# A change to a kernel

A Trainium2 kernel in raw Bass. Each change is traced through the code before it is run; then its result is given, and at the end why.

## The inputs

From the reference program:

~~~python
kernel_name = 'mk_gnn_preln_d2_gnn_r8_7b1fc5'
~~~

The reference program's inputs, by name, type and shape:

~~~text
x: float32 [6250, 96]
src: int32 [206250]
dst: int32 [206250]
edge_attr_96: float32 [206250, 96]
L0_gnn_W1: float32 [96, 192]
L0_gnn_b1: float32 [192]
L0_gnn_W2: float32 [192, 96]
L0_gnn_b2: float32 [96]
L0_gnn_eps: float32 [1]
L1_gnn_qW: float32 [96, 96]
L1_gnn_kW: float32 [96, 96]
L1_gnn_vW: float32 [96, 96]
~~~

## The kernel

This version passes the check below. Parts that the changes do not touch are left out, as marked.

~~~python
from contextlib import ExitStack
import numpy as np
import concourse.bass as bass
from concourse import mybir
from concourse.alu_op_type import AluOpType as ALU
F32 = mybir.dt.float32
F16 = mybir.dt.float16
BF16 = mybir.dt.bfloat16
I32 = mybir.dt.int32
ACT = mybir.ActivationFunctionType
AX = mybir.AxisListType
P = 128
N = 6250
D = 96
HID = 192
HEADS, DH = 4, 24
E = 206250
NT = -(-N // P)
NP = NT * P
TAIL = N - (NT - 1) * P
EP, EC = 110, 1875
BS = 15
EB = EC // BS
NB = EP * EB
HALO = (EB - 1) * BS + P - EC
DW = 2
NW = NP // DW
WB = -(-NW // P)
WT = P // DW
G = 8
NGT = WT // G
HG = 4
NH = WT // HG
CODE = DW * NT
CD = 32
NCW = NP // CD
CPT = P // CD
CK = 5
CWIN = 2 * CK * P
CW = 484
NC_ = -(-NP // CW)
CT = CW // 4
LASTW = NP - (NC_ - 1) * CW
LN_EPS = 1e-5
CLIP = 10.0
EXP_LO = float(np.exp(-10.0))
REST_LO = float(np.exp(-20.0))
GTILES = E // P
GREST = E - GTILES * P
NBATCH = -(-NT // 4)
NSTORE = -(-NBATCH // 2)
def build(nc, x, src, dst, attr, W1, b1, W2, b2, eps, qW, kW, vW, out):
    ctx = ExitStack()
    with ctx:
        def dram(name, shape, dt):
            return nc.dram_tensor(name, shape, dt).ap()
# ... lines 57 to 65 left out
        flag_i = ctx.enter_context(nc.sbuf_tensor("flag_i", [1, 1], I32))
        ident = ctx.enter_context(nc.sbuf_tensor("ident", [P, P], F32))
        ones = ctx.enter_context(nc.sbuf_tensor("ones", [P, P], F32))
        with ExitStack() as mid:
            hpart = mid.enter_context(nc.sbuf_tensor("hpart", [P, NT, 3, D], F16))
            codes = mid.enter_context(nc.sbuf_tensor("codes", [P, WB * P], F16))
            lanes = mid.enter_context(nc.sbuf_tensor("lanes", [P, WB * P], F16))
            coarse_i = mid.enter_context(nc.sbuf_tensor("coarse_i", [1, NCW], I32))
            vb = ctx.enter_context(nc.sbuf_tensor("vb", [P, NT, HEADS, 32], F32, side="right"))
            prelude(nc, x, src, dst, eps, h_d, xe_d, dstf_d, first_d, keys_d, hpart, codes, lanes, coarse_i, flag_i, ident,
                    ones, vb)
            kb = ctx.enter_context(nc.sbuf_tensor("kb", [P, NP], F32, side="right"))
# ... lines 78 to 80 left out
def tools(nc, ctx):
    def sb(name, shape, dt):
        return ctx.enter_context(nc.sbuf_tensor(name, shape, dt))
    def ps(name, shape, dt=F32):
        return ctx.enter_context(nc.psum_tensor(name, shape, dt))
    def sem(name):
        return ctx.enter_context(nc.semaphore(name))
    return sb, ps, sem
def linker(eng, done):
    n = [0]
    def link(ins):
        n[0] += 1
        ins.then_inc(done, 1)
        eng.wait_ge(done, n[0])
    return link
def prelude(nc, x, src, dst, eps, h_d, xe_d, dstf_d, first_d, keys_d, hpart, codes, lanes, coarse_i, flag_i, ident,
            ones, vb):
    ctx = ExitStack()
    with ctx:
        sb, ps, sem = tools(nc, ctx)
# ... lines 101 to 156 left out
        RG = 512 // (EB + 1)
# ... lines 158 to 187 left out
        def _(act):
# ... lines 189 to 200 left out
            act.dma_start(h_d.rearrange("(t p) f -> p t f", p=P), sq[:, :, :]).then_inc(x_out, 16)
            act.activation(hpart[:, :, 0, :], sq[:, :, :], ACT.Copy).then_inc(part_ready, 1)
            act.wait_ge(rest_ready, 1)
            act.activation(hpart[:, :, 1, :], xc[:, :, :], ACT.Copy).then_inc(part_ready, 1)
            for g in range(len(groups)):
                act.wait_ge(wt_ready, g + 1)
                cols = slice(4 * g * P, (4 * g + len(groups[g])) * P)
                act.activation(lanes[:, cols], wt[:, g % 2, 1, 0:len(groups[g]) * P], ACT.Copy).then_inc(lane_out, 1)
        @block.gpsimd
        def _(pool):
# ... lines 211 to 233 left out
        def _(pe):
# ... lines 235 to 252 left out
            for g, blocks in enumerate(groups):
# ... lines 254 to 257 left out
                for i in range(2):
                    for j in range(len(blocks)):
                        last = pe.transpose(wt[:, g % 2, i, j * P:(j + 1) * P], kf[:, g % 2, i, j, :], ident[:, :])
                last.then_inc(wt_ready, 1)
        @block.vector
        def _(dve):
# ... lines 264 to 285 left out
            for g, blocks in enumerate(rgroups):
                dve.wait_ge(rowp_ready, g + 1)
                n = len(blocks)
                blocks = slice(blocks[0], blocks[0] + n)
                rows = rowp[:, g % 2, 0:n * (EB + 1)].rearrange("p (b k) -> p b k", k=EB + 1)
                dve.tensor_copy(cnt[:, blocks], rows[:, :, EB])
                link(dve.tensor_tensor(less[:, blocks, :], rows[:, :, 0:EB],
                                       thr[:, blocks].unsqueeze(2).to_broadcast([P, n, EB]), ALU.is_lt))
                dve.tensor_reduce(first_c[:, blocks], less[:, blocks, :], axis=AX.X, op=ALU.add).then_inc(rowp_used, 1)
            dve.wait_ge(rowp_used, len(rgroups))
            link(dve.scalar_tensor_tensor(out=first[:, :], in0=cnt[:, :], scalar=float(EB), in1=first_c[:, :],
                                          op0=ALU.mult, op1=ALU.add))
# ... lines 298 to 338 left out
            def convert(g):
                n = len(groups[g])
                dve.wait_ge(krow_in[g], 16 * n)
                if g >= 2:
                    dve.wait_ge(wt_ready, g - 1)
                rows = krow[:, 4 * g:4 * g + n, :]
                dve.tensor_scalar(kpart[:, g % 2, 0, 0:n, :], rows, 7, None, ALU.logical_shift_right)
                link(dve.tensor_scalar(kpart[:, g % 2, 1, 0:n, :], rows, P - 1, None, ALU.bitwise_and))
                dve.tensor_tensor(kf[:, g % 2, 0, 0:n, :], kpart[:, g % 2, 0, 0:n, :],
                                  kbase[:, 4 * g:4 * g + n].unsqueeze(2).to_broadcast([P, n, P]), ALU.subtract)
                dve.tensor_copy(kf[:, g % 2, 1, 0:n, :], kpart[:, g % 2, 1, 0:n, :]).then_inc(kf_ready, 1)
            def clamp(g):
                m = len(groups[g])
                dve.wait_ge(wt_ready, g + 1)
                dve.tensor_scalar(codes[:, 4 * g * P:(4 * g + m) * P], wt[:, g % 2, 0, 0:m * P],
                                  1000.0, -1000.0, ALU.min, ALU.max).then_inc(code_out, 1)
            for g in range(len(groups)):
                convert(g)
                if g == 1:
                    dve.wait_ge(part_ready, 2)
                    dve.tensor_tensor(hpart[:, :, 2, :], xc[:, :, :], hpart[:, :, 1, :], ALU.subtract)
                if g >= 1:
                    clamp(g - 1)
            clamp(len(groups) - 1)
def graph(nc, src, dst, attr, W1, b1, W2, b2, qW, kW, vW, h_d, xe_d, aggr_d, dstf_d, count_d, xh_d, q_d, hpart, codes,
          lanes, coarse_i, flag_i, kb, vb, ident, ones):
    count_rows = count_d[0:NP * NP, :].rearrange("(r c) o -> r (c o)", c=NP)
    ctx = ExitStack()
    with ctx:
        sb, ps, sem = tools(nc, ctx)
        slab = sb("slab", [P, 2, NT, P], F16)
        rowsT = sb("rowsT", [P, 4, 8 * P], F32)
        sums = sb("sums", [P, 4, D], F32)
        attr_w = sb("attr_w", [P, 2, CPT, CK, D], F32)
# ... lines 373 to 399 left out
        cen = sb("cen", [P, D], F32)
        sq = sb("sq2", [P, D], F32)
        xh = sb("xh", [P, D], F32)
        mean = sb("mean2", [P, 1], F32)
        rstd = sb("rstd2", [P, 1], F32)
        h2T = sb("h2T", [D, P], F32)
        qt = sb("qt", [P, P], F32)
        lane_i = sb("lane_i", [P, 1], I32)
        lane = sb("lane", [P, 1], F32)
        g_src = sb("g_src", [P, 1], I32)
        g_dst = sb("g_dst", [P, 1], I32)
        g_part = sb("g_part", [P, 2], I32)
        g_rec = sb("g_rec", [P, 4], F32)
        g_attr = sb("g_attr", [P, D], F32)
        g_h = sb("g_h", [P, D], F32)
        g_keys = sb("g_keys", [P, 2, P], F32)
        g_eq = sb("g_eq", [P, 3, P], F32)
        g_low = sb("g_low", [P, P], F32)
        g_first = sb("g_first", [P, 2, P], F32)
        g_dup = sb("g_dup", [P, 2], F32)
        g_cnt = sb("g_cnt", [P, 1], F32)
        g_tmp = sb("g_tmp", [P, 4], F32)
        g_idx = sb("g_idx", [P, 4], I32)
        g_sum = sb("g_sum", [P, D], F32)
        carrier = sb("carrier", [P, 4], F32)
        grp = ps("grp", [P, 2, 512])
        acc = ps("acc", [P, 2, 512])
        tp = ps("tp", [P, 2, 512])
        pn = ps("pn", [P, 2, 512])
        base_ready, set_done, w_in, w_zero = (sem(n) for n in ("base_ready", "set_done", "w_in", "w_zero"))
        w_turned, spare_s = sem("w_turned"), sem("spare_s")
        attr_in, attr_done = [sem("attr_in0"), sem("attr_in1")], [sem("attr_done0"), sem("attr_done1")]
        dst_in, rel_ready, dst_ready = [sem("dst_in0"), sem("dst_in1")], sem("rel_ready"), sem("dst_ready")
        oh_ready, grp_ready, slab_part = sem("oh_ready"), sem("grp_ready"), sem("slab_part")
        tp_ready, tp_used, rows_ready = sem("tp_ready"), sem("tp_used"), sem("rows_ready")
        rows_out = [sem(f"rows_out{i}") for i in range(4)]
        sum_step, aggr_s, aggr_in = sem("sum_step"), sem("aggr_s"), sem("aggr_in")
        aT_p, aT_s, hid_p, hid_s, mlp_p, xe_in = (sem(n) for n in ("aT_p", "aT_s", "hid_p", "hid_s", "mlp_p", "xe_in"))
        x1_s, var_s, std_s, h2_s, xh_s, step_s = (sem(n) for n in ("x1_s", "var_s", "std_s", "h2_s", "xh_s", "step_s"))
        h2T_p, h2T_s, qkv_p, qkv_s, xh_out, q_out = (sem(n) for n in ("h2T_p", "h2T_s", "qkv_p", "qkv_s", "xh_out", "q_out"))
        g_zero_out, g_in, g_dve, g_idx_ready = sem("g_zero_out"), sem("g_in"), sem("g_dve"), sem("g_idx_ready")
        g_h_in, g_keys_in, g_keysT, g_m_ready, g_summed = sem("g_h_in"), sem("g_keys_in"), sem("g_keysT"), sem("g_m_ready"), sem("g_summed")
        g_padded, g_out, g_zeroed, g_low_ready = sem("g_padded"), sem("g_out"), sem("g_zeroed"), sem("g_low_ready")
        g_carrier, g_done = sem("g_carrier"), sem("g_done")
        block = ctx.enter_context(nc.Block())
        def late(eng, s, value):
            if not (isinstance(value, int) and value <= 0):
                eng.wait_ge(s, value)
        def rows_of(eng, j):
            return bass.ds(j * P if isinstance(j, int) else eng.snap(j * P), P)
        def all_tiles(eng, tile):
            tile(0, 0, True, False, False, False)
            tile(1, 1, True, True, False, False)
            tile(2, 0, True, True, True, False)
            tile(3, 1, True, True, True, True)
            tile(4, 0, True, True, True, True)
            tile(5, 1, True, True, True, True)
            with eng.Fori(0, (NT - 7) // 2) as i:
                tile(2 * i + 6, 0, True, True, True, True)
                tile(2 * i + 7, 1, True, True, True, True)
            tile(NT - 1, 0, True, True, True, True)
            tile(NT, 1, False, True, True, True)
            tile(NT + 1, 0, False, False, True, True)
            tile(NT + 2, 1, False, False, False, True)
        def tiles_of(batch):
            return range(4 * batch, min(4 * batch + 4, NT))
        turn_slots = [hg for hg in range(1, NH) if hg not in (5, 13)]
        assert len(turn_slots) == NBATCH
        def batch_at(hg):
            return turn_slots.index(hg) if hg in turn_slots else None
        @block.sync
        def _(sp):
            fast = sp.value_load(flag_i[0:1, 0:1], min_val=0, max_val=1)
            def load_xe(j):
                at = rows_of(sp, j)
                late(sp, x1_s, j)
                sp.dma_start(xe[:, :], xe_d[at, :]).then_inc(xe_in, 16)
            def store_node(j):
                at = rows_of(sp, j)
                sp.wait_ge(xh_s, j + 1)
                sp.wait_ge(qkv_s, 3 * j + 2)
                sp.dma_start(xh_d[at, :], xh[:, :]).then_inc(xh_out, 16)
                sp.dma_start(q_d[:, at], qt[:, :]).then_inc(q_out, 16)
            with sp.If(fast == 1):
                def tile(b, par, windows, turns, node, attend):
                    if windows:
                        firsts = [sp.value_load(coarse_i[0:1, bass.ds(b * CPT + w, 1)], min_val=0, max_val=E - CWIN)
                                  for w in range(CPT)]
                        late(sp, rel_ready, 2 * b - 2)
                        for h in range(2):
                            if h == 1 and attend and not (isinstance(b, int) and b == 3):
                                store_node(b - 4)
                            late(sp, attr_done[h], b)
                            for w, first in enumerate(firsts):
                                sp.dma_start(attr_w[:, h, w, :, :].rearrange("p k c -> p (k c)"),
                                             attr[bass.ds(first, CWIN), :].rearrange("(h p k) c -> h p (k c)", h=2, k=CK)[h]
                                             ).then_inc(attr_in[h], 16)
                            if h == 0:
                                for w, first in enumerate(firsts):
                                    sp.dma_start(dst_w[:, par, :, w, :],
                                                 dstf_d[bass.ds(first, CWIN)].rearrange("(h p k) -> p h k", h=2, k=CK)
                                                 ).then_inc(dst_in[par], 16)
                    if node:
                        load_xe(b - 2)
                    if attend and not windows:
                        store_node(b - 4)
                all_tiles(sp, tile)
                store_node(NT - 1)
            with sp.Else():
                sp.wait_ge(g_zeroed, 1)
                with sp.Fori(0, NT) as j:
                    for c in range(7):
                        sp.dma_start(count_rows[bass.ds(j * P, P), 7 * P * c:7 * P * (c + 1)], rowsT[:, 0, 0:7 * P]
                                     ).then_inc(g_zero_out, 16)
                    sp.dma_start(aggr_d[bass.ds(j * P, P), :], rowsT[:, 0, 0:D]).then_inc(g_zero_out, 16)
                sp.dma_start(count_d[NP * NP:NP * NP + NP, :].rearrange("(p c) o -> p (c o)", c=NT),
                             rowsT[:, 0, 0:NT]).then_inc(g_zero_out, 16)
                sp.dma_start(aggr_d[NP:NP + P, :], rowsT[:, 0, 0:D]).then_inc(g_zero_out, 16)
                sp.wait_ge(g_zero_out, 16 * (8 * NT + 2))
                def load(t, rows, at):
                    if not isinstance(t, int):
                        sp.wait_ge(g_out, t * 32)
                    with nc.allow_non_contiguous_dma(reason="ids one by one"):
                        sp.dma_start(g_src[0:rows, :], src[bass.ds(at, rows)].rearrange("(p c) -> p c", c=1)).then_inc(g_in, 16)
                        sp.dma_start(g_dst[0:rows, :], dst[bass.ds(at, rows)].rearrange("(p c) -> p c", c=1)).then_inc(g_in, 16)
                    sp.dma_start(g_attr[0:rows, :], attr[bass.ds(at, rows), :]).then_inc(g_in, 16)
                load(0, P, 0)
                with sp.Fori(1, GTILES) as t:
# ... lines 528 to 532 left out
                def node(j):
                    at = rows_of(sp, j)
                    late(sp, aT_p, j)
                    sp.dma_start(aggr[:, :], aggr_d[at, :]).then_inc(aggr_in, 16)
                    load_xe(j)
                    store_node(j)
# ... lines 539 to 544 left out
        def _(pool):
# ... lines 546 to 553 left out
            with pool.If(fast == 1):
                def tile(b, par, windows, turns, node, attend):
                    if windows:
                        pool.wait_ge(dst_in[par], 8 * CPT * (b - par) + 16 * CPT)
                        late(pool, dst_ready, 2 * b - 2)
                        for h in range(2):
                            pool.tensor_tensor(rel[:, par, h, :, :], dst_w[:, par, h, :, :],
                                               base[:, bass.ds(b * CPT, CPT)].unsqueeze(2).to_broadcast([P, CPT, CK]),
                                               ALU.subtract).then_inc(rel_ready, 1)
                    if node:
                        j = b - 2
                        pool.wait_ge(rows_ready, j + 1)
                        late(pool, aT_p, j)
                        pool.tensor_tensor(aggr[:, :], sums[:, 0, :], sums[:, 1, :], ALU.add).then_inc(sum_step, 1)
                        pool.wait_ge(sum_step, 2 * j + 1)
                        pool.tensor_tensor(aggr[:, :], aggr[:, :], sums[:, 2, :], ALU.add).then_inc(sum_step, 1)
                        pool.wait_ge(sum_step, 2 * j + 2)
                        pool.tensor_tensor(aggr[:, :], aggr[:, :], sums[:, 3, :], ALU.add).then_inc(aggr_s, 1)
# ... lines 572 to 598 left out
        def _(dve):
# ... lines 600 to 614 left out
            STEPS = 10
            def turn_weights():
                dve.wait_ge(w_in, 112)
                dve.tensor_scalar(wqk[:, 0, 2:4, :], wqk[:, 0, 2:4, :], -1.0, None, ALU.mult).then_inc(w_turned, 1)
            def stepper(j, done):
                n = [done]
                def step(ins):
                    n[0] += 1
                    ins.then_inc(step_s, 1)
                    dve.wait_ge(step_s, STEPS * j + n[0])
                return step, n
            def node_first(j):
                step, n = stepper(j, 0)
                dve.wait_ge(mlp_p, j + 1)
                dve.wait_ge(xe_in, 16 * j + 16)
                late(dve, xh_s, j)
                dve.tensor_tensor(x1[:, :], pn[:, 0, 0:D], xe[:, :], ALU.add).then_inc(x1_s, 1)
                dve.wait_ge(x1_s, j + 1)
                step(dve.tensor_reduce(mean[:, :], x1[:, :], axis=AX.X, op=ALU.add))
                step(dve.tensor_scalar(mean[:, :], mean[:, :], 1.0 / D, None, ALU.mult))
                step(dve.tensor_scalar(cen[:, :], x1[:, :], mean[:, 0:1], None, ALU.subtract))
                step(dve.tensor_tensor(sq[:, :], cen[:, :], cen[:, :], ALU.mult))
                step(dve.tensor_reduce(rstd[:, :], sq[:, :], axis=AX.X, op=ALU.add))
                dve.tensor_scalar(rstd[:, :], rstd[:, :], 1.0 / D, LN_EPS, ALU.mult, ALU.add).then_inc(var_s, 1)
                assert n[0] == 5
            def node_second(j):
                step, n = stepper(j, 5)
                dve.wait_ge(std_s, j + 1)
                step(dve.reciprocal(rstd[:, :], rstd[:, :]))
                dve.tensor_scalar(cen[:, :], cen[:, :], rstd[:, 0:1], 0.0, ALU.mult, ALU.max).then_inc(h2_s, 1)
                dve.wait_ge(h2_s, j + 1)
                late(dve, xh_out, 16 * j)
                dve.tensor_tensor(xh[:, :], x1[:, :], cen[:, :], ALU.add).then_inc(xh_s, 1)
                dve.nop().then_inc(step_s, STEPS - n[0])
            def node_qkv(j):
                at = rows_of(dve, j)
                dve.wait_ge(qkv_p, j + 1)
                dve.tensor_scalar(kb[:, at], pn[:, 0, P:2 * P], spare[:, 1:2], None, ALU.add).then_inc(qkv_s, 1)
                late(dve, q_out, 16 * j)
                dve.tensor_scalar(qt[:, :], pn[:, 0, 0:P], spare[:, 0:1], None, ALU.add).then_inc(qkv_s, 1)
                dve.tensor_copy(vb[:, bass.ds(j, 1), :, 0:DH],
                                pn[:, 0, 2 * P:2 * P + D].rearrange("p (t h d) -> p t h d", t=1, h=HEADS)
                                ).then_inc(qkv_s, 1)
            with dve.If(fast == 1):
                def finish(st, par):
                    dve.wait_ge(tp_ready, (st + 1) * NBATCH)
                    late(dve, aggr_s, st)
                    dve.tensor_copy(sums[:, :, :].rearrange("p a f -> p (a f)"), acc[:, par, 0:4 * D]
                                    ).then_inc(rows_ready, 1)
                def tile(b, par, windows, turns, node, attend):
                    for gi in range(NGT):
                        if windows:
                            g, s = b * NGT + gi, gi % 2
                            late(dve, grp_ready, 2 * g - 2)
                            cols = bass.ds(b * WT + gi * G, G)
                            code_2 = codes[:, cols].rearrange("p (g i) -> p g i", i=2)
                            lane_2 = lanes[:, cols].rearrange("p (g i) -> p g i", i=2)
                            dve.tensor_tensor(code_oh[:, s, :, :, :],
                                              iota_g[:, :, :].unsqueeze(1).to_broadcast([P, G // 2, CODE, 2]),
                                              code_2.unsqueeze(2).to_broadcast([P, G // 2, CODE, 2]), ALU.is_equal)
                            dve.tensor_tensor(lane_oh[:, s, :, :, :],
                                              place_g[:, :, :].unsqueeze(1).to_broadcast([P, G // 2, P, 2]),
                                              lane_2.unsqueeze(2).to_broadcast([P, G // 2, P, 2]),
                                              ALU.is_equal).then_inc(oh_ready, 1)
                            if gi % 4 == 0:
                                h = gi // 4
                                dve.wait_ge(rel_ready, 2 * b + h + 1)
                                late(dve, attr_done[h], b)
                                dve.tensor_tensor(dst_oh[:, h, :, :, :].rearrange("p w k d -> p (w k) d"),
                                                  seat[:, :].unsqueeze(1).to_broadcast([P, CPT * CK, CD]),
                                                  rel[:, par, h, :, :].rearrange("p w k -> p (w k)").unsqueeze(2)
                                                  .to_broadcast([P, CPT * CK, CD]), ALU.is_equal).then_inc(dst_ready, 1)
                            if isinstance(b, int) and b == 1 and gi == 0:
                                turn_weights()
                        if attend and gi == 0:
                            node_first(b - 3)
                        if node and gi == 1:
                            finish(b - 2, par)
                        if attend and gi == 2:
                            node_second(b - 3)
                        if attend and gi == 5:
                            node_qkv(b - 3)
                all_tiles(dve, tile)
            with dve.Else():
                turn_weights()
                dve.memset(g_low[:, :], 1.0).then_inc(g_low_ready, 1)
                dve.memset(g_src[:, :], 0)
                dve.memset(g_dst[:, :], 0)
                dve.memset(g_attr[:, :], 0.0)
                dve.memset(rowsT[:, 0, :], 0.0).then_inc(g_zeroed, 1)
                dve.wait_ge(g_zeroed, 1)
                dve.wait_ge(g_low_ready, 2)
                def work(t):
                    steps = [0]
                    def step(ins):
                        steps[0] += 1
                        ins.then_inc(g_dve, 1)
                        dve.wait_ge(g_dve, t * 25 + steps[0])
                    dve.wait_ge(g_in, (t + 1) * 48)
                    step(dve.tensor_copy(g_rec[:, 1:2], g_dst[:, :]))
                    step(dve.tensor_copy(g_rec[:, 2:3], g_src[:, :]))
                    step(dve.tensor_scalar(g_part[:, 0:1], g_src[:, :], 7, None, ALU.logical_shift_right))
                    step(dve.tensor_scalar(g_part[:, 1:2], g_src[:, :], P - 1, None, ALU.bitwise_and))
                    step(dve.scalar_tensor_tensor(out=g_rec[:, 0:1], in0=g_rec[:, 1:2], scalar=float(NT),
                                                  in1=g_part[:, 0:1], op0=ALU.mult, op1=ALU.add))
                    step(dve.tensor_copy(g_rec[:, 3:4], g_part[:, 1:2]))
                    step(dve.tensor_copy(g_keys[:, 0, :], g_rec[:, 1:2].to_broadcast([P, P])))
                    dve.tensor_copy(g_keys[:, 1, :], g_rec[:, 2:3].to_broadcast([P, P])).then_inc(g_keys_in, 1)
                    dve.tensor_copy(g_idx[:, 0:1], g_rec[:, 2:3]).then_inc(g_idx_ready, 1)
                    dve.wait_ge(g_keysT, t + 1)
                    step(dve.tensor_scalar(g_eq[:, 0, :], grp[:, 0, 0:P], g_rec[:, 1:2], None, ALU.is_equal))
                    step(dve.tensor_scalar(g_eq[:, 1, :], grp[:, 0, P:2 * P], g_rec[:, 2:3], None, ALU.is_equal))
                    step(dve.tensor_tensor(g_eq[:, 2, :], g_eq[:, 0, :], g_eq[:, 1, :], ALU.mult))
                    step(dve.tensor_reduce(g_cnt[:, :], g_eq[:, 2, :], axis=AX.X, op=ALU.add))
                    step(dve.tensor_tensor(g_first[:, 0, :], g_eq[:, 0, :], g_low[:, :], ALU.mult))
                    step(dve.tensor_tensor(g_first[:, 1, :], g_eq[:, 2, :], g_low[:, :], ALU.mult))
                    step(dve.tensor_reduce(g_dup[:, :], g_first[:, :, :], axis=AX.X, op=ALU.max))
# ... lines 732 to 749 left out
                def padding(t):
                    dve.wait_ge(g_out, t * 32)
                    dve.memset(g_attr[:, :], 0.0)
                    dve.memset(g_src[:, :], NP - 1)
                    dve.memset(g_dst[:, :], NP - 1).then_inc(g_padded, 1)
# ... lines 755 to 766 left out
        def _(act):
            fast = act.value_load(flag_i[0:1, 0:1], min_val=0, max_val=1)
            act.dma_start(w1[:, :], W1).then_inc(w_in, 16)
            act.dma_start(w2[:, :, :], W2.rearrange("(a p) n -> p a n", a=2)).then_inc(w_in, 16)
            with nc.allow_non_contiguous_dma(reason="192 numbers"):
                act.dma_start(b1c[:, :], b1.rearrange("(a p) -> p a", a=2)).then_inc(w_in, 16)
            act.dma_start(b2r[:, :], b2.rearrange("(a n) -> a n", a=1)).then_inc(w_in, 16)
            act.dma_start(wv[:, :], vW).then_inc(w_in, 16)
            act.wait_ge(w_zero, 1)
            for n, w in enumerate((qW, kW)):
                act.dma_start(wqk[:, n, :, 0:DH], w.rearrange("p (h d) -> p h d", h=HEADS)).then_inc(w_in, 16)
            act.wait_ge(spare_s, 2)
            def weights_in(b):
                if isinstance(b, int) and b == 2:
                    act.wait_ge(w_in, 112)
            def node_aT(j):
                act.wait_ge(aT_p, j + 1)
                act.activation(aT[:, :], pn[0:D, 0, 0:P], ACT.Copy).then_inc(aT_s, 1)
            def node_hidden(j):
                act.wait_ge(hid_p, j + 1)
                for a in range(2):
                    last = act.activation(hid[:, a, :], pn[0:D, 1, a * P:(a + 1) * P], ACT.Relu, bias=b1c[:, a:a + 1])
                last.then_inc(hid_s, 1)
            def node_std(j):
                act.wait_ge(var_s, j + 1)
                act.activation(rstd[:, :], rstd[:, :], ACT.Sqrt).then_inc(std_s, 1)
            def node_h2T(j):
                act.wait_ge(h2T_p, j + 1)
                act.activation(h2T[:, :], pn[0:D, 1, 0:P], ACT.Copy).then_inc(h2T_s, 1)
            with act.If(fast == 1):
                def rows(st, par, batch):
                    tiles = tiles_of(batch)
                    n = st * NBATCH + batch
                    store = batch // 2
                    buf = store % 4
                    half = batch % 2 * 4 * P
                    if batch % 2 == 0:
                        per_tile = len(range(buf, NSTORE, 4))
                        late(act, rows_out[buf], 16 * (per_tile * st + store // 4))
                    act.wait_ge(tp_ready, n + 1)
                    act.activation(rowsT[:, buf, half:half + len(tiles) * P], tp[:, (par + batch) % 2, 0:len(tiles) * P],
                                   ACT.Copy).then_inc(tp_used, 1)
                    if batch % 2 == 1 or batch == NBATCH - 1:
                        cols = slice(store * 8 * P, (4 * batch + len(tiles)) * P)
                        act.wait_ge(tp_used, n + 1)
                        act.dma_start(count_rows[bass.ds(st * P, P), cols], rowsT[:, buf, 0:cols.stop - cols.start]
                                      ).then_inc(rows_out[buf], 16)
                def tile(b, par, windows, turns, node, attend):
                    weights_in(b)
                    for hg in range(NH):
                        if windows:
                            act.wait_ge(grp_ready, b * NH + hg + 1)
                            act.activation(slab[:, par, :, hg * HG * DW:(hg + 1) * HG * DW].rearrange("p t (w d) -> p t w d", d=DW),
                                           grp[:, hg % 2, 0:HG * CODE].rearrange("p (w t d) -> p t w d", w=HG, d=DW),
                                           ACT.Copy).then_inc(slab_part, 1)
                        if turns and hg >= 1 and batch_at(hg - 1) is not None:
                            rows(b - 1, 1 - par, batch_at(hg - 1))
                        if turns and hg == NH - 1:
                            rows(b - 1, 1 - par, NBATCH - 1)
                        if attend:
                            if hg == 2:
                                node_std(b - 3)
                            elif hg == 7:
                                node_h2T(b - 3)
                        if node:
                            if hg == 11:
                                node_aT(b - 2)
                            elif hg == 12:
                                node_hidden(b - 2)
                all_tiles(act, tile)
                for buf in range(4):
                    act.wait_ge(rows_out[buf], 16 * NT * len(range(buf, NSTORE, 4)))
            with act.Else():
                weights_in(2)
                def node(j):
                    node_aT(j)
                    node_hidden(j)
                    node_std(j)
                    node_h2T(j)
                node(0)
                with act.Fori(1, NT) as j:
                    node(j)
        @block.tensor
        def _(pe):
            fast = pe.value_load(flag_i[0:1, 0:1], min_val=0, max_val=1)
            pe.wait_ge(set_done, 1)
            def weights_in(b):
                if isinstance(b, int) and b == 2:
                    pe.wait_ge(w_in, 112)
                    pe.wait_ge(w_turned, 1)
            def node_aT(j):
                late(pe, qkv_s, 3 * j)
                pe.transpose(pn[0:D, 0, 0:P], aggr[:, :], ident[:, :]).then_inc(aT_p, 1)
            def node_hidden(j):
                pe.wait_ge(aT_s, j + 1)
                for a in range(2):
                    last = pe.matmul(pn[0:D, 1, a * P:(a + 1) * P], w1[:, a * D:(a + 1) * D], aT[:, :], start=True, stop=True)
                last.then_inc(hid_p, 1)
            def node_mlp(j):
                pe.wait_ge(hid_s, j + 1)
                pe.matmul(pn[:, 0, 0:D], ones[0:1, :], b2r[:, :], start=True, stop=False)
                pe.matmul(pn[:, 0, 0:D], hid[:, 0, :], w2[:, 0, :], start=False, stop=False)
                pe.matmul(pn[:, 0, 0:D], hid[:, 1, :], w2[:, 1, :], start=False, stop=True).then_inc(mlp_p, 1)
            def node_h2T(j):
                pe.wait_ge(h2_s, j + 1)
                pe.transpose(pn[0:D, 1, 0:P], cen[:, :], ident[:, :]).then_inc(h2T_p, 1)
            def node_qkv(j):
                pe.wait_ge(h2T_s, j + 1)
                for n in range(2):
                    pe.matmul(pn[:, 0, n * P:(n + 1) * P], wqk[:, n, :, :].rearrange("p h r -> p (h r)"), h2T[:, :],
                              start=True, stop=True)
                pe.matmul(pn[:, 0, 2 * P:2 * P + D], h2T[:, :], wv[:, :], start=True, stop=True).then_inc(qkv_p, 1)
            with pe.If(fast == 1):
                def turn(st, par, batch):
                    n = st * NBATCH + batch
                    late(pe, tp_used, n - 1)
                    for j, t in enumerate(tiles_of(batch)):
                        pe.matmul(acc[:, par, 0:3 * D], slab[:, par, t, :],
                                  hpart[:, t, :, :].rearrange("p a f -> p (a f)"),
                                  start=(t == 0), stop=(t == NT - 1), skip_group_check=True)
                        last = pe.matmul(tp[:, (par + batch) % 2, j * P:(j + 1) * P], slab[:, par, t, :], ident16[:, :],
                                         start=True, stop=True)
                    last.then_inc(tp_ready, 1)
                def attrs(b, par, h):
                    pe.wait_ge(dst_ready, 2 * b + h + 1)
                    pe.wait_ge(attr_in[h], 16 * CPT * b + 16 * CPT)
                    if h == 0:
                        late(pe, rows_ready, b - 1)
                    for k in range(CK):
                        for w in range(CPT):
                            last = pe.matmul(acc[CD * w:CD * w + CD, par, 3 * D:4 * D], dst_oh[:, h, w, k, :],
                                             attr_w[:, h, w, k, :], start=(h == 0 and k == 0), stop=(h == 1 and k == CK - 1),
                                             skip_group_check=True)
                    last.then_inc(attr_done[h], 1)
                def tile(b, par, windows, turns, node, attend):
                    weights_in(b)
                    for hg in range(NH):
                        if windows:
                            s = hg // 2 % 2
                            if hg % 2 == 0:
                                pe.wait_ge(oh_ready, b * NGT + hg // 2 + 1)
                            late(pe, slab_part, b * NH + hg - 1)
                            for w in range(HG):
                                i = hg % 2 * HG + w
                                last = pe.matmul(grp[:, hg % 2, w * CODE:(w + 1) * CODE], lane_oh[:, s, i // 2, :, i % 2],
                                                 code_oh[:, s, i // 2, :, i % 2], start=True, stop=True)
                            last.then_inc(grp_ready, 1)
                            if hg == 5:
                                attrs(b, par, 0)
                        if turns and hg == 0:
                            attrs(b - 1, 1 - par, 1)
                        if turns and batch_at(hg) is not None:
                            if hg == 1:
                                pe.wait_ge(slab_part, b * NH)
                            turn(b - 1, 1 - par, batch_at(hg))
                        if attend:
                            if hg == 6:
                                node_h2T(b - 3)
                            elif hg == 8:
                                node_qkv(b - 3)
                        if node:
                            if hg == 10:
                                pe.wait_ge(aggr_s, b - 1)
                                node_aT(b - 2)
                            elif hg == 12:
                                node_hidden(b - 2)
                            elif hg == 13:
                                node_mlp(b - 2)
                all_tiles(pe, tile)
            with pe.Else():
                weights_in(2)
                def match(t):
                    pe.wait_ge(g_keys_in, t + 1)
                    for c in range(2):
                        last = pe.matmul(grp[:, 0, c * P:(c + 1) * P], g_keys[:, c, :], ident[:, :],
                                         start=True, stop=True)
                    last.then_inc(g_keysT, 1)
                    pe.wait_ge(g_m_ready, t + 1)
                    pe.matmul(acc[:, 0, 0:D], g_eq[:, 0, :], g_attr[:, :], start=True, stop=True).then_inc(g_summed, 1)
# ... lines 946 to 948 left out
                def node(j):
                    pe.wait_ge(aggr_in, 16 * j + 16)
                    node_aT(j)
                    node_hidden(j)
                    node_mlp(j)
                    node_h2T(j)
                    node_qkv(j)
# ... lines 956 to 958 left out
def attention(nc, count_d, xh_d, kb, q_d, vb, ident, out):
    ctx = ExitStack()
    LAG = 3
    C = 7
    assert NT % C == 0
    R = 4
    assert NT % R == 1
    CREDIT = R
    with ctx:
        sb, ps, sem = tools(nc, ctx)
# ... lines 969 to 985 left out
        tiny_set, acc_out, tq_ready, den_s, o_ready, o_out = (sem(n) for n in (
            "tiny_set", "acc_out", "tq_ready", "den_s", "o_ready", "o_out"))
        rows = count_d[0:NP * NP, :].rearrange("(r c) o -> r (c o)", c=NP)
        block = ctx.enter_context(nc.Block())
        def ring(t):
            return R if t == NT - 1 else t % R
        def counted(eng, c, t):
            eng.wait_ge(t_in[t % C], 16 * (NT // C) * c + 16 * (t // C + 1))
        def all_chunks(eng, chunk, end):
            assert NC_ % 2 == 1 and LASTW % 4 == 0
            chunk(0, 0, False, CW)
            with eng.Fori(0, (NC_ - 3) // 2) as i:
                chunk(2 * i + 1, 1, True, CW)
                chunk(2 * i + 2, 0, True, CW)
            chunk(NC_ - 2, 1, True, CW)
            chunk(NC_ - 1, 0, True, LASTW)
            end(NC_ - 1, 0, LASTW)
        @block.sync
        def _(sp):
            def chunk(c, par, after, wd):
                cols = bass.ds(c * CW if isinstance(c, int) else sp.snap(c * CW), wd)
                if after:
                    sp.wait_ge(sc_a, (c - 1) * NT)
                    sp.wait_ge(sc_b, (c - 1) * NT)
                sp.dma_start(qb[:, par, 0:wd], q_d[:, cols]).then_inc(q_in, 16)
                for t in [1, 0] + list(range(2, NT)):
                    n = c * NT + t
                    if t >= C or after and t > 0:
                        sp.wait_ge(w_a, n - C + 1)
                        sp.wait_ge(w_b, n - C + 1)
                    sp.dma_start(cnt[:, t % C, 0:wd], rows[t * P:(t + 1) * P, cols]).then_inc(t_in[t % C], 16)
                    if t == 3 * C:
                        if after:
                            store(c - 1, CT, CT)
                        sp.dma_start(xh[0:wd // 4, :, :], xh_d[cols, :].rearrange("(t p) f -> p t f", p=wd // 4)
                                     ).then_inc(xh_in, 16)
            def store(c, ct, last):
                sp.wait_ge(o_ready, c + 1)
                res3 = res[:, :, :, :].rearrange("p t h d -> p t (h d)")
                if last == ct:
                    sp.dma_start(out[bass.ds(c * CW, CW), :].rearrange("(t p) f -> p t f", p=CT),
                                 res3).then_inc(o_out, 16)
                    sp.wait_ge(o_out, 16 * (c + 1))
                else:
                    sp.dma_start(out[c * CW:c * CW + 3 * ct, :].rearrange("(t p) f -> p t f", p=ct),
                                 res3[0:ct, 0:3, :]).then_inc(o_out, 16)
                    sp.dma_start(out[c * CW + 3 * ct:N, :], res3[0:last, 3, :]).then_inc(o_out, 16)
                    sp.wait_ge(o_out, 16 * (c + 2))
            all_chunks(sp, chunk, lambda c, par, wd: store(c, wd // 4, N - c * CW - 3 * (wd // 4)))
        @block.tensor
        def _(pe):
            pe.nop().then_inc(pv_done, CREDIT)
            pe.nop().then_inc(tq_ready, 1)
            def scores(t, par, wd):
                banks = [sca[:, 0, 0:wd], sca[:, 1, 0:wd], scb[:, (par + t) % 2, 0, 0:wd], scb[:, (par + t) % 2, 1, 0:wd]]
                for q, bank in enumerate(banks):
                    last = pe.matmul(bank, kb[32 * q:32 * q + 32, t * P:(t + 1) * P],
                                     qb[32 * q:32 * q + 32, par, 0:wd], start=True, stop=True)
                    if q == 1:
                        last.then_inc(sc_a, 1)
                last.then_inc(sc_b, 1)
            def weigh(c, par, t, wd):
                n = c * NT + t
                pe.wait_ge(w_b, n + 1)
                pe.wait_ge(w_a, n + 1)
                for pair, w in ((1, wb), (0, wa)):
                    for h in range(2):
                        q = 2 * pair + h
                        last = pe.matmul(acc[32 * q:32 * q + 32, par, 0:wd], vb[:, t, q, :],
                                         w[:, ring(t), h, 0:wd], start=(t == 0), stop=(t == NT - 1))
                last.then_inc(pv_done, 1)
            def turn(c, par, ct):
                pe.wait_ge(acc_out, c + 1)
                for i in range(4):
                    last = pe.transpose(acc[0:ct, par, i * P:(i + 1) * P], accs[:, i * ct:(i + 1) * ct],
                                        ident[:, :])
                last.then_inc(tq_ready, 1)
            def chunk(c, par, after, wd):
                pe.wait_ge(q_in, 16 * (c + 1))
                for t in range(NT):
# ... lines 1066 to 1071 left out
                    if t >= LAG:
                        if t == LAG and after:
                            pe.wait_ge(den_s, 3 * c)
                        weigh(c, par, t - LAG, wd)
                    elif after:
                        weigh(c - 1, 1 - par, NT - LAG + t, CW)
                    if t == LAG + 2 and after:
                        turn(c - 1, 1 - par, CT)
            def end(c, par, wd):
                for t in range(NT - LAG, NT):
                    weigh(c, par, t, wd)
                turn(c, par, wd // 4)
# ... lines 1084 to 1086 left out
            def chunk(c, par, after, wd):
                for t in range(NT):
                    n, r = c * NT + t, ring(t)
                    act.wait_ge(sc_b, n + 1)
                    act.activation(scb[:, (par + t) % 2, 0, 0:wd], scb[:, (par + t) % 2, 0, 0:wd],
                                   ACT.Relu).then_inc(relu_0, 1)
                    act.wait_ge(relu_0, n + 1)
                    act.wait_ge(relu_1, n + 1)
                    act.activation(scb[:, (par + t) % 2, :, 0:wd], scb[:, (par + t) % 2, :, 0:wd],
                                   ACT.Exp, scale=-1.0).then_inc(exp_b, 1)
                    act.wait_ge(clip_a, n + 1)
                    act.activation(wa[:, r, :, 0:wd], wa[:, r, :, 0:wd], ACT.Exp).then_inc(exp_a, 1)
            all_chunks(act, chunk, lambda c, par, wd: None)
        @block.gpsimd
        def _(pool):
            pool.memset(tiny[:, :, 0:2, :], 1e-8).then_inc(tiny_set, 1)
            pool.memset(tiny[:, :, 2:4, :], 1e-8 * EXP_LO).then_inc(tiny_set, 1)
            def add(c, ct):
                pool.wait_ge(den_s, 3 * c + 6)
                pool.wait_ge(xh_in, 16 * (c + 1))
                pool.tensor_tensor(res[0:ct, :, :, :], res[0:ct, :, :, :],
                                   xh[0:ct, :, :].rearrange("p t (h d) -> p t h d", h=HEADS), ALU.add).then_inc(o_ready, 1)
            def chunk(c, par, after, wd):
                for t in range(NT):
                    n, r = c * NT + t, ring(t)
                    counted(pool, c, t)
                    pool.wait_ge(exp_a, n + 1)
                    pool.tensor_tensor(wa[:, r, :, 0:wd], wa[:, r, :, 0:wd],
                                       cnt[:, t % C, 0:wd].unsqueeze(1).to_broadcast([P, 2, wd]),
                                       ALU.mult).then_inc(w_a, 1)
                    if t == LAG + 7 and after:
                        add(c - 1, CT)
            all_chunks(pool, chunk, lambda c, par, wd: add(c, wd // 4))
        @block.vector
        def _(dve):
            dve.nop().then_inc(den_s, 3)
            dve.wait_ge(tiny_set, 2)
            def weights(c, par, t, wd):
                n = c * NT + t
                counted(dve, c, t)
                dve.wait_ge(exp_b, n + 1)
                dve.wait_ge(pv_done, n - R + 1 + CREDIT)
                dve.scalar_tensor_tensor(out=wb[:, ring(t), :, 0:wd], in0=scb[:, (par + t) % 2, :, 0:wd], scalar=REST_LO,
                                         in1=cnt[:, t % C, 0:wd].unsqueeze(1).to_broadcast([P, 2, wd]),
                                         op0=ALU.max, op1=ALU.mult).then_inc(w_b, 1)
            def take(c, par, wd):
                dve.wait_ge(pv_done, (c + 1) * NT + CREDIT)
                dve.wait_ge(tq_ready, c + 1)
                dve.tensor_copy(accs[:, 0:wd], acc[:, par, 0:wd]).then_inc(acc_out, 1)
            def divide(c, par, ct):
                dve.wait_ge(tq_ready, c + 2)
                num = acc[0:ct, par, :].rearrange("p (t h d) -> p t h d", t=4, h=HEADS)
                dve.tensor_tensor(den[0:ct, :, :, :], num[:, :, :, DH:DH + 1], tiny[0:ct, :, :, :], ALU.add).then_inc(den_s, 1)
                dve.wait_ge(den_s, 3 * c + 4)
                dve.reciprocal(den[0:ct, :, :, :], den[0:ct, :, :, :]).then_inc(den_s, 1)
                dve.wait_ge(den_s, 3 * c + 5)
                dve.wait_ge(xh_in, 16 * (c + 1))
                dve.tensor_tensor(res[0:ct, :, :, :], num[:, :, :, 0:DH],
                                  den[0:ct, :, :, :].to_broadcast([ct, 4, HEADS, DH]), ALU.mult).then_inc(den_s, 1)
            def chunk(c, par, after, wd):
                for t in range(NT):
# ... lines 1148 to 1154 left out
                    weights(c, par, t, wd)
                    if after and t == LAG:
                        take(c - 1, 1 - par, CW)
                    if after and t == LAG + 4:
                        divide(c - 1, 1 - par, CT)
            def end(c, par, wd):
                take(c, par, wd)
                divide(c, par, wd // 4)
            all_chunks(dve, chunk, end)
_INS = ["x", "src", "dst", "edge_attr_96", "L0_gnn_W1", "L0_gnn_b1", "L0_gnn_W2", "L0_gnn_b2", "L0_gnn_eps",
        "L1_gnn_qW", "L1_gnn_kW", "L1_gnn_vW"]
def kernel(**inputs):
# ... lines 1167 to 1172 left out
    for name in _INS:
        a = _np.ascontiguousarray(inputs[name])
        arrays[f"in_{name}"] = a
        args.append(nc.dram_tensor(f"in_{name}", a.shape, _mybir.dt.from_np(a.dtype), kind="ExternalInput").ap())
    args.append(nc.dram_tensor("out_x", (N, D), _mybir.dt.float32, kind="ExternalOutput").ap())
# ... lines 1178 to 1181 left out
~~~

## The check

Each version is built for the chip and then run in the instruction-level simulator with its race detector on. The run must end, and the outputs must be finite and agree with the reference within bounds. A version can fail by a data race, a semaphore race, a deadlock, NaN or inf, wrong values, a read of memory that it has not written, or a refusal by the build. The simulator fills memory that was never written with NaN and refuses most reads of bytes that still belong to an earlier tile. The race detector takes semaphore waits and drains, with what follows from them, as order. Queue order serves between TensorE's matmuls and transposes, except in the row-tile case below; on another engine it does not order a compute instruction's write after an earlier compute instruction's read, whatever the distance. It also counts as data races, when nothing orders them, two engines on one PSUM bank and 32-partition quadrant, reads included; two matmuls from different row tiles of one tiling mode into one bank and quadrant; and two Pool instructions in which different Q7 cores both read or both write the same 16 partitions, the cores being counted from each operand's start partition. A wait on an engine's compute instruction covers its earlier compute instructions. Most reads of SBUF or PSUM bytes last written under another tensor's name are refused, padding included.

## Change 1, to the kernel above

~~~diff
--- before.py
+++ after.py
@@ -431,7 +431,7 @@
         attr_in, attr_done = [sem("attr_in0"), sem("attr_in1")], [sem("attr_done0"), sem("attr_done1")]
         dst_in, rel_ready, dst_ready = [sem("dst_in0"), sem("dst_in1")], sem("rel_ready"), sem("dst_ready")
         oh_ready, grp_ready, slab_part = sem("oh_ready"), sem("grp_ready"), sem("slab_part")
-        tp_ready, tp_used, rows_ready = sem("tp_ready"), sem("tp_used"), sem("rows_ready")
+        tp_ready, tp_used, tp_used_v, rows_ready = (sem(n) for n in ("tp_ready", "tp_used", "tp_used_v", "rows_ready"))
         rows_out = [sem(f"rows_out{i}") for i in range(4)]
         sum_step, aggr_s, aggr_in = sem("sum_step"), sem("aggr_s"), sem("aggr_in")
         aT_p, aT_s, hid_p, hid_s, mlp_p, xe_in = (sem(n) for n in ("aT_p", "aT_s", "hid_p", "hid_s", "mlp_p", "xe_in"))
@@ -465,6 +465,17 @@
             return range(4 * batch, min(4 * batch + 4, NT))
         turn_slots = [hg for hg in range(1, NH) if hg not in (5, 13)]
         assert len(turn_slots) == NBATCH
+        dve_batches = {3: 3, 8: 6, 10: 7}
+        copied_by_dve = sorted(dve_batches)
+        copied_by_act = [n for n in range(NBATCH) if n not in dve_batches]
+        def wait_copied(eng, st, batch):
+            if batch in dve_batches:
+                eng.wait_ge(tp_used_v, len(copied_by_dve) * st + copied_by_dve.index(batch) + 1)
+            else:
+                eng.wait_ge(tp_used, len(copied_by_act) * st + copied_by_act.index(batch) + 1)
+        def wait_buffer(eng, st, store):
+            per_tile = len(range(store % 4, NSTORE, 4))
+            late(eng, rows_out[store % 4], 16 * (per_tile * st + store // 4))
         def batch_at(hg):
             return turn_slots.index(hg) if hg in turn_slots else None
         @block.sync
@@ -656,6 +667,14 @@
                                 pn[:, 0, 2 * P:2 * P + D].rearrange("p (t h d) -> p t h d", t=1, h=HEADS)
                                 ).then_inc(qkv_s, 1)
             with dve.If(fast == 1):
+                def rows(st, par, batch):
+                    tiles = tiles_of(batch)
+                    store = batch // 2
+                    half = batch % 2 * 4 * P
+                    wait_buffer(dve, st, store)
+                    dve.wait_ge(tp_ready, st * NBATCH + batch + 1)
+                    dve.tensor_copy(rowsT[:, store % 4, half:half + len(tiles) * P],
+                                    tp[:, (par + batch) % 2, 0:len(tiles) * P]).then_inc(tp_used_v, 1)
                 def finish(st, par):
                     dve.wait_ge(tp_ready, (st + 1) * NBATCH)
                     late(dve, aggr_s, st)
@@ -694,6 +713,10 @@
                             node_second(b - 3)
                         if attend and gi == 5:
                             node_qkv(b - 3)
+                        if turns:
+                            for batch in copied_by_dve:
+                                if dve_batches[batch] == gi:
+                                    rows(b - 1, 1 - par, batch)
                 all_tiles(dve, tile)
             with dve.Else():
                 turn_weights()
@@ -800,15 +823,16 @@
                     store = batch // 2
                     buf = store % 4
                     half = batch % 2 * 4 * P
-                    if batch % 2 == 0:
-                        per_tile = len(range(buf, NSTORE, 4))
-                        late(act, rows_out[buf], 16 * (per_tile * st + store // 4))
-                    act.wait_ge(tp_ready, n + 1)
-                    act.activation(rowsT[:, buf, half:half + len(tiles) * P], tp[:, (par + batch) % 2, 0:len(tiles) * P],
-                                   ACT.Copy).then_inc(tp_used, 1)
+                    if batch not in dve_batches:
+                        wait_buffer(act, st, store)
+                        act.wait_ge(tp_ready, n + 1)
+                        act.activation(rowsT[:, buf, half:half + len(tiles) * P], tp[:, (par + batch) % 2, 0:len(tiles) * P],
+                                       ACT.Copy).then_inc(tp_used, 1)
                     if batch % 2 == 1 or batch == NBATCH - 1:
                         cols = slice(store * 8 * P, (4 * batch + len(tiles)) * P)
-                        act.wait_ge(tp_used, n + 1)
+                        wait_copied(act, st, 2 * store)
+                        if batch % 2 == 1:
+                            wait_copied(act, st, batch)
                         act.dma_start(count_rows[bass.ds(st * P, P), cols], rowsT[:, buf, 0:cols.stop - cols.start]
                                       ).then_inc(rows_out[buf], 16)
                 def tile(b, par, windows, turns, node, attend):
@@ -878,8 +902,10 @@
                 pe.matmul(pn[:, 0, 2 * P:2 * P + D], h2T[:, :], wv[:, :], start=True, stop=True).then_inc(qkv_p, 1)
             with pe.If(fast == 1):
                 def turn(st, par, batch):
-                    n = st * NBATCH + batch
-                    late(pe, tp_used, n - 1)
+                    if batch >= 2:
+                        wait_copied(pe, st, batch - 2)
+                    elif not (isinstance(st, int) and st == 0):
+                        wait_copied(pe, st - 1, batch - 2 + NBATCH)
                     for j, t in enumerate(tiles_of(batch)):
                         pe.matmul(acc[:, par, 0:3 * D], slab[:, par, t, :],
                                   hpart[:, t, :, :].rearrange("p a f -> p (a f)"),
~~~

### Trace

1. The hunks in order.
 - Semaphores: `tp_used_v` is added, and the tuple has four names for four strings.
 - Helpers: `dve_batches = {3: 3, 8: 6, 10: 7}`, the two copied lists, `wait_copied` (tp_used, tp_used_v) and `wait_buffer` (rows_out).
 - Vector: a new `rows` copies a `tp` bank into `rowsT` and increments `tp_used_v`.
 - Vector `tile`: calls it at gi 3, 6 and 7 when `turns`.
 - Scalar `rows`: skips the copy for batches 3, 8 and 10, waits for the buffer on every own copy, and waits for both halves before the DMA.
 - Tensor `turn`: the wait on `tp_used` becomes `wait_copied` of batch-2.

2. Constants. NT = 49, NBATCH = 13, NSTORE = 7, NH = 16, NGT = 8. `turn_slots` is 1,2,3,4,6,7,8,9,10,11,12,14,15, so batch 3 is issued at hg 4, batch 8 at hg 10 and batch 10 at hg 12. `copied_by_act` is [0,1,2,4,5,6,7,9,11,12], ten entries; `copied_by_dve` is [3,8,10].

3. Do the counts agree with the increments? Scalar raises `tp_used` ten times a tile, in list order. Vector raises `tp_used_v` three times, in the order 3, 8, 10, since gi rises 3, 6, 7. For st = 0, batch 9 waits `tp_used >= 8`, its eighth entry. For st = 5, batch 10 waits `tp_used_v >= 18`, and batch 12 waits `tp_used >= 60`. Each semaphore has one incrementing engine whose queue is strict FIFO, so no other increment can stand in for the one meant.

4. Does Tensor still wait for the right bank? The bank is `(par + batch) % 2`. Within a tile, batch n shares a bank with n-2. Across tiles par flips and 13 is odd: batch 12 of st lies in bank par, and batch 1 of st+1 in `(1-par+1) % 2` = par. Batch 0 of the next tile shares with batch 11. The code waits for `batch - 2 + NBATCH`, that is 11 or 12 of st-1, which matches. At st = 0, batches 0 and 1 have no predecessor and skip the wait. In the loop st is not an int, so the wait is emitted.

5. Can Vector and Scalar, or Vector and Tensor, meet in one `tp` bank? The PSUM page of the Trainium skill counts any two engines in one bank and quadrant as a collision, reads included. Take batches 1, 3, 5. Tensor's batch 3 waits for `tp_used` of 1, and Vector reads after `tp_ready >= 13*st + 4`, so Scalar's read of 1 is earlier. Batch 5 waits for `tp_used_v` of 3, and Scalar reads 5 after `tp_ready`. Batches 6, 8, 10, 12 chain the same way: 8 waits on `tp_used`, 10 on `tp_used_v` of 8, 12 on `tp_used_v` of 10. No pair is left loose.

6. `rowsT` reuse. Could a Vector write overtake a DMA still reading the buffer? Buffer 1 holds stores 1 and 5, and `per_tile` is 2. Batch 3 (store 1) waits `rows_out[1] >= 32*st`, which is store 5 of st-1. Batch 10 (store 5) waits `32*st + 16`, which is store 1 of this tile. Batch 8 (store 4, buffer 0) waits `rows_out[0] >= 32*st + 16`. At st = 0 batch 3 skips through `late`, with the buffer unused. The DMA page says only the full 16 means that the data has landed; two DMAs on one `rows_out` are never in flight together, because the later needs copies that waited for the earlier. So these totals are exact.

7. Scalar's odd batches lost the cover of the even copy where the even one moved: batches 9 and 11. Both now call `wait_buffer` themselves, since it runs for every batch outside `dve_batches`. That closes the removed `if batch % 2 == 0` condition.

8. The DMA's inputs. Store 1 waits for batch 2 (`tp_used`) and batch 3 (`tp_used_v`). Store 4 waits for 8 (`tp_used_v`) and 9. Store 5 waits for 10 and 11. Store 6 has batch 12 only: `2 * store` = 12, and the odd branch is skipped. Its columns are 48*128 to 49*128, one tile wide, all written. Stores 0, 2 and 3 wait for two Scalar copies. Nothing unwritten is sent.

9. Deadlock at gi 3? Vector issues the one-hots for hg 6 and 7, then blocks on batch 3. Tensor reaches hg 4 with `oh_ready` of gi 2 and `slab_part >= 16b+3` (Scalar's hg 2), and batch 3 waits for Scalar's copy of batch 1 at hg 3. Scalar first blocks on batch 3 at hg 5. Vector's earlier `node_second` needs `std_s`, from Scalar's hg 2. No edge points forward.

10. At gi 6: Tensor's hg 10 needs one-hots of gi 5, Scalar's hg 8 slab part, and the copy of batch 6, made at Scalar's hg 9. `turn` precedes `pe.wait_ge(aggr_s, b - 1)` in that hg. Before it, hg 8 `node_qkv` needs Scalar's hg 7, which needs `node_h2T` at Tensor's hg 6 and `h2_s` from gi 2. The buffer wait needs store 0, sent at Scalar's hg 3. Scalar blocks on batch 8 only at hg 12, when batch 9 is handled.

11. At gi 7: Tensor's hg 12 needs one-hots of gi 6, Scalar's hg 10, and `tp_used_v` of batch 8, raised at gi 6. It now also passes hg 10's `aggr_s`, from Pool, fed by `finish` at gi 1, and `node_aT`'s `qkv_s >= 3(b-2)`, met by gi 5. One-hots for hg 14 and 15 are already issued when Vector blocks. The store 1 DMA was sent at Scalar's hg 5. Tensor's `attrs` at hg 5 needs `rows_ready >= b-1`, raised at gi 1. This stays acyclic.

12. Edge tiles. Tile 1 turns with st = 0 as an int; tile NT has no windows but still turns, with the same slots: batch 3 at gi 3 after Tensor's hg 4, and `node_qkv` at gi 5 before batch 8. Tiles NT+1 and NT+2 do not turn on any engine. Scalar's closing `rows_out` totals count DMAs, whose number is unchanged.

13. Did the old `tp_used` or `tp_ready` waits also guard `slab`? Scalar rewrites `slab[par]` at tile b+2, after waiting `tp_ready` for batch 12 of tile b, which it still copies. That wait covers Tensor's earlier reads.

14. Operands. Vector copies fp32 PSUM to fp32 SBUF, one source and at most 512 columns in one bank; the PSUM page allows the read. No space is added, only one semaphore. The left-out lines of `graph` could hold another use of `tp_used`; the printed ones show none.

15. Weighing: the riskiest new access is Vector's read of `tp` beside Scalar's and Tensor's use of the same banks, closed by `wait_copied(pe, st, batch - 2)` together with `dve.wait_ge(tp_ready, st * NBATCH + batch + 1)`. Next is its write to `rowsT`, closed by `wait_buffer(dve, st, store)`. No fault was found, so a pass is forecast.

Verdict before the run: it passes the check (chance of passing: 91 in 100).

### Result

The version passed the check. It also gave the right result on a Trainium2 chip.

## Why change 1 passed

A near version failed with a data race:

~~~text
RaceCondition: Single-core race (core 0)
WRITE(rowsT) without proper synchronization with prior op READ(rowsT) that updates rows_out0 to 16, but this WRITE only waited on rows_out0 >= 0. The prior op is SDMA packets on HWDGE queue of Activation (qActDynamicHW) engines 0,1,2,3,4,5,6,7,8,9,10,11,12,13,14,15 (#11 on engine 0).
Prior Instruction I-3219 : ACT DMACopy wait:S[tp_used]>=2 out=[dt.float32@count_d_set:[[6272, 128], [1, 1024]]] in=[dt.float32@rowsT_set:[[4096, 128], [1, 1024]]] queue=qActDynamicHW mode=Copy oob_is_err=True cce_op=AluOpType.bypass single_packet=False ant_dge_precooked=True  update:S[rows_out0]+=16
[cut]
~~~

From that version to this one:

~~~diff
--- before.py
+++ after.py
@@ -825,6 +825,5 @@
                     half = batch % 2 * 4 * P
                     if batch not in dve_batches:
-                        if batch % 2 == 0:
-                            wait_buffer(act, st, store)
+                        wait_buffer(act, st, store)
                         act.wait_ge(tp_ready, n + 1)
                         act.activation(rowsT[:, buf, half:half + len(tiles) * P], tp[:, (par + batch) % 2, 0:len(tiles) * P],
~~~

The weak point is a `rowsT` buffer whose even half is now copied by Vector and whose odd half is still copied by Scalar. In the kernel before the change the even copy carried the `rows_out` wait, and the odd copy came later on the same Scalar queue. Moving batches 8 and 10 takes that cover from batches 9 and 11. The unconditional `wait_buffer(act, st, store)` restores it: batch 9 (store 4, buffer 0) waits for `32*st + 16`, batch 11 for the same value on buffer 1.

The near version kept `if batch % 2 == 0:`. Its message names a write to `rowsT` that waited only on `rows_out0 >= 0`, against I-3219, a DMA that waits for `tp_used` of 2, sends 1024 columns and raises `rows_out0` to 16: store 0 of tile 0. The message does not name the writer. It is likely Scalar's copy of batch 9. Vector's batch 8 waits for 16, but Scalar learns of that only through `wait_copied`, after its own write. `tp_ready` for batch 9 does not help, since Tensor has then waited only for batch 7.

The rule comes from the code and the message. The DMA page adds that only the full 16 means completion. The near version on a chip: not run.

The trace in hindsight. The forecast was right. Step 7 decided it: it named batches 9 and 11 as the ones that lost the even copy's wait, and the line by which both get it back. Step 6 supplied the buffer totals, which recount correctly. The pass settles for the simulator the bank chain of step 5 and the slot-by-slot deadlock walk of steps 9 to 12; the chip run gave the right result as well. Step 14 left open another use of `tp_used` in unprinted lines; the result shows none that breaks the check. Step 15 ranked the `tp` bank reads as riskier than the `rowsT` reuse, while the near version failed on that reuse.

To carry over. When some copies into a shared buffer move to another engine, list the copies left behind that relied on a moved copy's wait for the buffer's earlier DMA, and check that each engine that writes the buffer has its own ordering after that DMA.
